# A change to a kernel

A Trainium2 kernel in raw Bass. Each change is traced through the code before it is run; then its result is given, and at the end why.

## The kernel

This version passes the check below. Parts that the changes do not touch are left out, as marked.

~~~python
from contextlib import ExitStack
import concourse.bass as bass
from concourse import mybir
ALU = mybir.AluOpType
ACT = mybir.ActivationFunctionType
AX = mybir.AxisListType
F32 = mybir.dt.float32
F16 = mybir.dt.float16
I32 = mybir.dt.int32
P = 128
LN_EPS = 1e-5
BN_EPS = 1e-5
WSCALE = 256.0
HSCALE = 16.0
W_BOUND = 120.0
H_BOUND = 2000.0
XSCALE = 2048.0
EPART = 125
W = 5
QUAD = 4
BPS = 2 * QUAD
STEPS = 10
GN = STEPS * BPS * W
SLOTS = 8
SPARE_ROWS = SLOTS * P
def ceil_div(a, b):
    return -(-a // b)
def chained(eng, sem):
    count = [0]
    def link(ins):
        count[0] += 1
        ins.then_inc(sem, 1)
        eng.wait_ge(sem, count[0])
    return link
def rsqrt(link, vec, r, root, var, t):
    link(vec.reciprocal(r, root))
    link(vec.scalar_tensor_tensor(out=t, in0=r, scalar=-0.5, in1=var, op0=ALU.mult, op1=ALU.mult))
    link(vec.tensor_tensor(t, t, r, ALU.mult))
    link(vec.scalar_tensor_tensor(out=r, in0=t, scalar=1.5, in1=r, op0=ALU.add, op1=ALU.mult))
def gnn_moe_kernel(nc, x, src, dst, eps, gw1, gb1, gw2, gb2, gamma, beta, rw, rb, ew1, eb1, ew2, eb2, out):
    N, D = x.shape
    E = src.shape[0]
    H = gw1.shape[1]
    NE, _, EH = ew1.shape
    T = ceil_div(N, P)
    LAST = N - (T - 1) * P
    KD = D // P
    KH = H // P
    EK = E // EPART
    GROUPS = ceil_div(N, GN)
    NP = GROUPS * GN
    BLOCKS = NP // W
    BC = ceil_div(BLOCKS, P)
    Z = T * W
    ZP = Z + 1
    CHUNKS = (N + NE * (P - 1)) // P
    TPP = T // (STEPS // 2)
    XG = 5
    XT = T // XG
    assert NP == T * P and D == 2 * P and EPART * EK == E and T % XG == 0 and QUAD * ZP <= 512
    DW = D + 1
    by_expert = nc.dram_tensor("by_expert", [CHUNKS * P, DW], F32, kind="Internal").ap()
    top = ExitStack()
    def sb(name, shape, dt, ctx=top):
        return ctx.enter_context(nc.sbuf_tensor(name, shape, dt))
    def psum(name, shape, dt, ctx):
        return ctx.enter_context(nc.psum_tensor(name, shape, dt))
    def sem(name, ctx):
        return ctx.enter_context(nc.semaphore(name))
    with top:
        ident = sb("ident", [P, P], F32)
        ones16 = sb("ones16", [P, P], F16)
        xt = sb("xt", [P, T, D], F32)
        xs = sb("xs", [P, T, DW], F32)
# ... lines 75 to 106 left out
        found = sb("found", [P, BC], F32, agg)
        dve, act_, pe_, pool_ = nc.vector, nc.scalar, nc.tensor, nc.gpsimd
        def gather_row(pool, c, gathered):
            for i, edges in enumerate((dst, src)):
                pool_.indirect_dma_start(
                    rows[:, c, i, :], None, edges.rearrange("(e a) -> e a", a=1),
                    bass.IndirectOffsetOnAxis(ap=idx[:, c:c + 1], axis=0)
                ).then_inc(gathered, 16)
        def turn_row(c, turned_ps):
            for i in range(2):
                last = pe_.transpose(turned_ps[:, i, c * P:(c + 1) * P], rowsf[:, c, i, :], ident[:])
            return last
        def unpack_rows(link, c0, c1, counted=None):
            n = (c1 - c0) * P
            s = slice(c0 * P, c1 * P)
            link(dve.tensor_scalar(ti[:, s], srcT[:, s], P - 1, None, ALU.bitwise_and))
            link(dve.tensor_copy(slo2[:, s], ti[:, s].unsqueeze(2).broadcast_to([P, n, 2])))
            link(dve.tensor_scalar(ti[:, s], srcT[:, s], P.bit_length() - 1, None, ALU.arith_shift_right))
            link(dve.tensor_tensor(f1[:, s], dstT[:, s], thr[:, s], ALU.subtract))
# ... lines 126 to 133 left out
            link(dve.scalar_tensor_tensor(out=f1[:, s], in0=f1[:, s], scalar=1.0, in1=f2[:, s],
                                          op0=ALU.add, op1=ALU.mult))
            link(dve.tensor_scalar(z2[:, s], f1[:, s].unsqueeze(2).broadcast_to([P, n, 2]), -1.0, None, ALU.add))
        BATCH = 4
        batches = [(t, min(BATCH, T - t)) for t in range(0, T, BATCH)]
        def turn_self(pe, i, selfT, self_turned, self_kept, xs_ready=None):
            t0, n = batches[i]
            if xs_ready is not None:
                pe.wait_ge(xs_ready, t0 + n)
            if i >= 1:
                pe.wait_ge(self_kept, KD * i)
            for k in range(KD):
                for j in range(n):
                    last = pe_.transpose(selfT[:, k, j * P:(j + 1) * P], xs[:, t0 + j, k * P:(k + 1) * P], ident[:])
            last.then_inc(self_turned, 1)
        def keep_self(act, i, selfT, self_turned, self_kept):
            t0, n = batches[i]
            act.wait_ge(self_turned, i + 1)
            for k in range(KD):
                act_.activation(hT[:, k, t0 * P:(t0 + n) * P], selfT[:, k, 0:n * P], ACT.Copy,
                                scale=selfw[:]).then_inc(self_kept, 1)
        class Pass:
            def __init__(self, tag, ctx):
                self.zoh = sb(f"zoh{tag}", [P, 2, BPS, ZP], F16, ctx)
                self.soh = sb(f"soh{tag}", [P, 2, BPS, P], F16, ctx)
                self.at = sb(f"at{tag}", [P, 2, T, GN], F16, ctx)
                self.build_ps = psum(f"build_ps{tag}", [P, 2, 2, 512], F32, ctx)
                self.h_ps = psum(f"h_ps{tag}", [P, 2, KD, 512], F32, ctx)
                names = ("onehots_ready", "built", "at_ready", "ax_done", "h_added")
                self.sems = [nc.alloc_semaphore(f"{n}{tag}") for n in names]
                self.s_oh, self.s_built, self.s_at, self.s_ax, self.s_h = self.sems
            def onehots(self, vec, step, u, wait):
                if wait:
                    vec.wait_ge(self.s_built, step - 1)
                for to, n, vals in ((self.zoh, ZP, z2), (self.soh, P, slo2)):
                    dve.tensor_tensor(
                        to[:, u].rearrange("p b (i two) -> p b i two", two=2),
                        iota16[:, 0:n].rearrange("p (i two) -> p i two", two=2).unsqueeze(1)
                        .broadcast_to([P, BPS, n // 2, 2]),
                        vals[:, bass.ds(step * BPS, BPS), :].unsqueeze(2).broadcast_to([P, BPS, n // 2, 2]),
                        ALU.is_equal).then_inc(self.s_oh, 1)
            def add(self, vec, g):
                vec.wait_ge(self.s_ax, g + 1)
                for k in range(KD):
                    cols = hT[:, k, g * GN:(g + 1) * GN]
                    dve.scalar_tensor_tensor(out=cols, in0=self.h_ps[:, g % 2, k, 0:GN], scalar=1.0 / XSCALE,
                                             in1=cols, op0=ALU.mult, op1=ALU.add).then_inc(self.s_h, 1)
            def vector_group(self, vec, g, self_kept=None):
                self.onehots(vec, g * STEPS, 0, g > 0)
                self.onehots(vec, g * STEPS + 1, 1, g > 0)
                if g == 2 and self_kept is not None:
                    vec.wait_ge(self_kept, KD * len(batches))
                if g >= 2:
                    self.add(vec, g - 2)
                with vec.Fori(1, STEPS // 2) as i:
                    self.onehots(vec, i * 2 + g * STEPS, 0, True)
                    self.onehots(vec, i * 2 + g * STEPS + 1, 1, True)
            def build(self, pe, step, u, wait):
                pe.wait_ge(self.s_oh, 2 * step + 2)
                if wait:
                    pe.wait_ge(self.s_at, 2 * step - 2)
                for b in range(BPS):
                    last = pe_.matmul(self.build_ps[:, u, b // QUAD, (b % QUAD) * ZP:(b % QUAD + 1) * ZP],
                                      self.soh[:, u, b, :], self.zoh[:, u, b, :], start=True, stop=True)
                last.then_inc(self.s_built, 1)
            def sums(self, g, t, start, stop):
                for k in range(KD):
                    for part in range(2):
                        last = pe_.matmul(
                            self.h_ps[:, g % 2, k, 0:GN],
                            xhl[:, bass.ds(t, 1), part, k * P:(k + 1) * P].rearrange("p a b -> p (a b)"),
                            self.at[:, g % 2, bass.ds(t, 1), :].rearrange("p a b -> p (a b)"),
                            start=start and part == 0, stop=stop and part == 1, skip_group_check=True)
                return last
            def pair(self, pe, g, i, first, final, split_ready=None, between=None):
# ... lines 209 to 225 left out
            def tensor_group(self, pe, g, split_ready=None):
                self.pair(pe, g, 0, True, False, split_ready)
                with pe.Fori(1, STEPS // 2 - 1) as i:
                    self.pair(pe, g, i, False, False, split_ready)
                self.pair(pe, g, STEPS // 2 - 1, False, True, split_ready)
            def keep(self, act, g, i, u):
                act.wait_ge(self.s_built, g * STEPS + 2 * i + u + 1)
                for q in range(2):
                    to = self.at[:, g % 2, :, bass.ds((2 * i + u) * BPS * W + q * QUAD * W, QUAD * W)]
                    fr = self.build_ps[:, u, q, 0:QUAD * ZP].rearrange("p (b z) -> p b z", z=ZP)[:, :, 0:Z]
                    act_.activation(to.rearrange("p t (b r) -> p b t r", r=W),
                                    fr.rearrange("p b (t r) -> p b t r", r=W), ACT.Copy).then_inc(self.s_at, 1)
            def scalar_group(self, act, g):
                if g >= 2:
                    act.wait_ge(self.s_ax, g - 1)
                with act.Fori(0, STEPS // 2) as i:
                    self.keep(act, g, i, 0)
                    self.keep(act, g, i, 1)
        with ExitStack() as ctx:
# ... lines 245 to 298 left out
            EARLY = 2
            def self_of(step):
                i = step - (STEPS - len(batches))
                return i if i >= 0 else None
            @block.sync
            def _(sp):
# ... lines 305 to 313 left out
                sp.dma_start(xt[0:LAST, T - 1, :], x[(T - 1) * P:N, :]).then_inc(s_x[XG - 1], 16)
                sp.dma_start(epsT[:], eps.rearrange("(a b) -> a b", a=1).broadcast_to([P, 1])).then_inc(s_eps, 16)
                for sbuf, dram in (
                    (w1[:], gw1.rearrange("(k p) h -> p k h", p=P)),
# ... lines 318 to 329 left out
            def _(pool):
                link = chained(pool, s_pool)
                pool_.iota(thr[:], [[W, BC * P]], base=0, channel_multiplier=0,
                           allow_small_or_imprecise_dtypes=True).then_inc(s_const, 1)
                pool_.memset(ones16[:], 1.0).then_inc(s_const, 1)
                pool_.memset(xt[:, T - 1, :], 0.0).then_inc(s_tail, 1)
                pool_.iota(thrc[:], [[W * P, BC]], base=0, channel_multiplier=W,
# ... lines 337 to 358 left out
            def _(pe):
                pe.wait_ge(s_hb, 1)
                pe.wait_ge(s_const, 3)
                for c in range(BC):
                    last = pe_.matmul(counts_ps[:, c:c + 1], heads_below[:, c * P:(c + 1) * P],
                                      ones16[0:EPART, 0:1], start=True, stop=True)
                last.then_inc(s_hc, 1)
                pe.wait_ge(s_late, 3)
# ... lines 367 to 371 left out
                def between(step):
                    if self_of(step) is not None:
                        turn_self(pe, self_of(step), selfT, s_selfT, s_self, s_xs)
# ... lines 375 to 380 left out
                pe.wait_ge(one.s_at, 2 * STEPS * GROUPS)
                pe_.matmul(one.build_ps[0:1, 0, 0, 0:1], foundp[:], ones32[:], start=True, stop=True)\
                   .then_inc(s_sum, 1)
                one.tensor_group(pe, GROUPS)
            @block.scalar
            def _(act):
                def keep_row(c):
                    act.wait_ge(s_rows[c], 32)
                    act_.activation(rowsf[:, c], rows[:, c], ACT.Copy).then_inc(s_rowsf, 1)
                    act.wait_ge(s_turned, c + 1)
                    s = slice(c * P, (c + 1) * P)
                    act_.activation(dstT[:, s], turned_ps[:, 0, s], ACT.Copy).then_inc(s_turnedk, 1)
                    act_.activation(srcT[:, s], turned_ps[:, 1, s], ACT.Copy).then_inc(s_turnedk, 1)
                def split(g):
                    act.wait_ge(s_xs, (g + 1) * XT)
                    act_.activation(xhl[:, g * XT:(g + 1) * XT, 0, :], xs[:, g * XT:(g + 1) * XT, 0:D],
                                    ACT.Copy).then_inc(s_hi, 1)
# ... lines 398 to 416 left out
            def _(vec):
                link = chained(vec, s_dve)
                def split_weights(j):
# ... lines 420 to 426 left out
                    elif what == 1:
                        vec.wait_ge(s_split, i + 1)
                        dve.scalar_tensor_tensor(out=lo, in0=w, scalar=WSCALE, in1=hi, op0=ALU.mult,
                                                 op1=ALU.subtract)
                    else:
                        for h in range(2):
                            dve.bn_stats(wst[:, 2 * i + h, :], w[:, h * (n // 2):(h + 1) * (n // 2)])
                def group_stats(g):
                    vec.wait_ge(s_x[g], 16 if g < XG - 1 else 32)
                    for t in range(g * XT, (g + 1) * XT):
                        dve.bn_stats(stats[:, t, :], xt[:, t, :]).then_inc(s_stats, 1)
# ... lines 438 to 466 left out
                def layernorm(a, b):
                    for t in range(a, b):
                        dve.tensor_scalar(xs[:, t, 0:D], xt[:, t, :], mv[:, t, 0:1], rstd[:, t:t + 1],
                                          ALU.subtract, ALU.mult).then_inc(s_xs, 1)
# ... lines 471 to 503 left out
        with nc.If(everything != E):
# ... lines 505 to 511 left out
                def _(pe):
                    for i in range(len(batches)):
                        turn_self(pe, i, selfT, s_selfT, s_self)
                @block.scalar
                def _(act):
                    for i in range(len(batches)):
                        keep_self(act, i, selfT, s_selfT, s_self)
                @block.vector
                def _(vec):
                    dve.memset(wanted[:], 0.0)
                    dve.memset(idx[:], 0)
                    dve.memset(counted[:], 1.0)
                @block.gpsimd
                def _(pool):
                    pool_.iota(edge_id[:], [[0, 1]], base=0, channel_multiplier=1,
                               allow_small_or_imprecise_dtypes=True)
            s_rows = nc.alloc_semaphore("rows_gathered_g")
            with nc.Fori(0, ceil_div(E, P)) as i:
                with ExitStack() as ctx:
                    turned_ps = psum("turned_ps_g", [P, 2, 1024], F32, ctx)
                    s_rowsf = nc.alloc_semaphore("rows_as_float_g")
                    s_turned = nc.alloc_semaphore("rows_turned_g")
                    s_dve = nc.alloc_semaphore("vector_chain_g")
                    with nc.Block() as block:
                        @block.gpsimd
                        def _(pool):
                            for c in range(BC):
                                gather_row(pool, c, s_rows)
                            pool.wait_ge(s_rows, (i + 1) * 32 * BC)
                        @block.tensor
                        def _(pe):
                            pe.wait_ge(s_rowsf, 1)
                            for c in range(BC):
                                last = turn_row(c, turned_ps)
                            last.then_inc(s_turned, 1)
                        @block.vector
                        def _(vec):
# ... lines 549 to 555 left out
                            link(dve.tensor_scalar(wanted[:], wanted[:], float(P), None, ALU.add))
                            link(dve.tensor_scalar(idx[:], wanted[:].broadcast_to([P, BC]), float(E - P), None,
                                                   ALU.min))
                            link(dve.tensor_scalar(skipped[:], wanted[:], float(E - P), 0.0, ALU.subtract, ALU.max))
# ... lines 560 to 566 left out
                        def _(vec):
                            for g in range(GROUPS):
                                again.vector_group(vec, g)
                            again.add(vec, GROUPS - 2)
                            again.add(vec, GROUPS - 1)
                        @block.tensor
                        def _(pe):
                            for g in range(GROUPS + 1):
                                again.tensor_group(pe, g)
                        @block.scalar
                        def _(act):
                            for g in range(GROUPS):
                                again.scalar_group(act, g)
# ... lines 580 to 584 left out
        EWC = KD * EH + D + 2
        ew = sb("ew", [P, NE, EWC], F32)
        C1, C2 = KD * EH, KD * EH + D
        with ExitStack() as ctx:
# ... lines 589 to 619 left out
            def _(pool):
                pool_.iota(nobody[:].rearrange("p (r i) -> p r i", i=SLOTS), [[0, CHUNKS // SLOTS], [P, SLOTS]], base=N,
                           channel_multiplier=1).then_inc(s_zeros, 1)
                pool_.memset(zeros[:], 0.0).then_inc(s_zeros, 1)
                pool.wait_ge(s_zeros, 2)
                pool_.memset(ew[EH:P, :, C1:EWC], 0.0).then_inc(s_ew0, 1)
                pool.wait_ge(s_ew0, 1)
                pool_.memset(ew[0:EH, :, C2:EWC], 0.0).then_inc(s_ew0, 1)
            @block.sync
            def _(sp):
# ... lines 630 to 636 left out
                pages_of = by_expert.rearrange("(c p) d -> p c d", p=P)
                sp.dma_start(pages_of[:, :, 0:D], zeros[:].unsqueeze(1).broadcast_to([P, CHUNKS, D]))\
                  .then_inc(s_zeroed, 16)
                sp.dma_start(pages_of[:, :, D], nobody[:].bitcast(F32), allow_slow_non_contiguous=True).then_inc(s_zeroed, 16)
                sp.dma_start(out[N:N + SPARE_ROWS, :].rearrange("(c p) d -> p c d", p=P),
                             zeros[:].unsqueeze(1).broadcast_to([P, SLOTS, D])).then_inc(s_zeroed, 16)
                sp.wait_ge(s_ew, 64)
                sp.wait_ge(s_zeroed, 48)
            PRODUCTS = ((0, 0), (0, 1), (1, 0))
            @block.tensor
            def _(pe):
                def up(g, u, wait):
                    pe.wait_ge(s_hlo, g + 1)
                    for m in range(KH):
                        if wait:
                            pe.wait_ge(s_relu, (g - 1) * KH + m + 1)
                        for k in range(KD):
                            for i, (a, b) in enumerate(PRODUCTS):
                                last = pe_.matmul(up_ps[:, m, 0:GN], w1s[:, a, k, m * P:(m + 1) * P],
                                                  hs[:, u, b, k, :], start=(k == 0 and i == 0),
                                                  stop=(k == KD - 1 and i == 2))
                        last.then_inc(s_up, 1)
                def down(g, u, wait):
                    if wait:
                        pe.wait_ge(s_kept, (g - 1) * KD)
                    for f in range(KD):
                        for m in range(KH):
                            if f == 0:
                                pe.wait_ge(s_hidlo, g * KH + m + 1)
                            for i, (a, b) in enumerate(PRODUCTS):
                                last = pe_.matmul(down_ps[:, u, f, 0:GN], w2s[:, a, m, f * P:(f + 1) * P],
                                                  hids[:, u, b, m, :], start=(m == 0 and i == 0),
                                                  stop=(m == KH - 1 and i == 2))
                        last.then_inc(s_down, 1)
# ... lines 671 to 682 left out
                pe.wait_ge(s_broken, 1)
                pe_.matmul(up_ps[0:1, 0, 0:1], brokenp[:], ones32[:], start=True, stop=True).then_inc(s_over, 1)
                down(GROUPS - 1, 1, True)
            @block.scalar
            def _(act):
                def high(g, u, wait):
                    if wait:
                        act.wait_ge(s_up, (g - 1) * KH)
                    act_.activation(hs[:, u, 0], hT[:, :, bass.ds(g * GN, GN)], ACT.Copy,
                                    scale=HSCALE).then_inc(s_hhi, 1)
# ... lines 693 to 696 left out
                    def high_part(m):
                        act.wait_ge(s_relu, g * KH + m + 1)
                        act_.activation(hids[:, u, 0, m, :], hid[:, u, m, :], ACT.Copy,
                                        scale=HSCALE).then_inc(s_hidhi, 1)
# ... lines 701 to 722 left out
            def _(vec):
                link = chained(vec, s_dve)
                def low(g, u):
                    vec.wait_ge(s_hhi, g + 1)
                    dve.scalar_tensor_tensor(out=hs[:, u, 1], in0=hT[:, :, bass.ds(g * GN, GN)], scalar=HSCALE,
                                             in1=hs[:, u, 0], op0=ALU.mult, op1=ALU.subtract).then_inc(s_hlo, 1)
                    for k in range(KD):
                        dve.bn_stats(hst[:, bass.ds(g * KD + k, 1), :].rearrange("p a b -> p (a b)"),
                                     hT[:, k, bass.ds(g * GN, GN)]).then_inc(s_stat, 1)
                def low_hid(g, u):
                    for m in range(KH):
                        vec.wait_ge(s_hidhi, g * KH + m + 1)
                        dve.scalar_tensor_tensor(out=hids[:, u, 1, m, :], in0=hid[:, u, m, :], scalar=HSCALE,
                                                 in1=hids[:, u, 0, m, :], op0=ALU.mult,
                                                 op1=ALU.subtract).then_inc(s_hidlo, 1)
                def keep(g, u, n):
                    for f in range(KD):
                        vec.wait_ge(s_down, g * KD + f + 1)
                        dve.tensor_scalar(yT[:, f, bass.ds(g * GN, GN)], down_ps[:, u, f, 0:GN],
                                          1.0 / (WSCALE * HSCALE), b2[:, f:f + 1], ALU.mult,
                                          ALU.add).then_inc(s_kept, 1)
                    for f in range(KD):
                        vec.wait_ge(s_kept, g * KD + f + 1)
                        dve.bn_stats(bstats[:, f, bass.ds(g, 1), :].rearrange("p a b -> p (a b)"),
                                     yT[:, f, bass.ds(g * GN, n)]).then_inc(s_stat, 1)
                def check_bounds():
                    NH = GROUPS * KD
# ... lines 750 to 762 left out
                    )):
                        to = breaks[:, 0:n[0] * (n[1] if len(n) > 1 else 1)]
                        if len(n) > 1:
                            to = to.rearrange("p (a b) -> p a b", b=n[1])
# ... lines 767 to 792 left out
        with nc.If(breaches != 0):
            nc.all_engine_barrier()
            with ExitStack() as ctx:
# ... lines 796 to 805 left out
                def _(pe):
                    def up(g, wait):
                        for m in range(KH):
                            if wait:
                                pe.wait_ge(s_relu, (g - 1) * KH + m + 1)
                            for k in range(KD):
                                last = pe_.matmul(up_ps[:, m, 0:GN], w1[:, k, m * P:(m + 1) * P],
                                                  hT[:, k, bass.ds(g * GN, GN)], start=(k == 0), stop=(k == KD - 1))
                            last.then_inc(s_up, 1)
                    def down(g, u, wait):
                        if wait:
                            pe.wait_ge(s_kept, (g - 1) * KD)
                        for f in range(KD):
                            for m in range(KH):
                                if f == 0:
                                    pe.wait_ge(s_relu, g * KH + m + 1)
                                last = pe_.matmul(down_ps[:, u, f, 0:GN], w2[:, m, f * P:(f + 1) * P],
                                                  hid[:, u, m, :], start=(m == 0), stop=(m == KH - 1))
                            last.then_inc(s_down, 1)
# ... lines 825 to 839 left out
                    def relu(g, u, wait):
                        if wait:
                            act.wait_ge(s_down, (g - 1) * KD)
                        for m in range(KH):
                            act.wait_ge(s_up, g * KH + m + 1)
                            act_.activation(hid[:, u, m, :], up_ps[:, m, 0:GN], ACT.Relu,
                                            bias=b1[:, m:m + 1]).then_inc(s_relu, 1)
# ... lines 847 to 852 left out
                def _(vec):
                    def keep(g, u, n):
                        for f in range(KD):
                            vec.wait_ge(s_down, g * KD + f + 1)
                            dve.tensor_scalar(yT[:, f, bass.ds(g * GN, GN)], down_ps[:, u, f, 0:GN], b2[:, f:f + 1],
                                              None, ALU.add).then_inc(s_kept, 1)
                        for f in range(KD):
                            vec.wait_ge(s_kept, g * KD + f + 1)
                            dve.bn_stats(bstats[:, f, bass.ds(g, 1), :].rearrange("p a b -> p (a b)"),
                                         yT[:, f, bass.ds(g * GN, n)]).then_inc(s_stat, 1)
# ... lines 863 to 866 left out
                    keep(GROUPS - 1, 1, N - (GROUPS - 1) * GN)
        onehot = sb("onehot", [P, T, NE], F16)
        row = sb("row", [P, T], I32)
        expert = sb("expert", [1, CHUNKS], I32)
        LB = 5
        NB = T // LB
        BN_ = LB * P
        HB = BN_ // 2
        UNITS = ceil_div(LB, 2)
        def unit_tiles(u):
            b, j = divmod(u, UNITS)
            return b * LB + 2 * j, min(2, LB - 2 * j)
        with ExitStack() as ctx:
# ... lines 880 to 898 left out
            upper = sb("upper", [P, P], F16, ctx)
            before = sb("before", [P, T + 1, NE], F16, ctx)
            picked = sb("picked", [P, 3, LB, NE], F32, ctx)
            per_token = sb("per_token", [P, 3, LB], F32, ctx)
# ... lines 903 to 926 left out
            m_ps = psum("m_ps", [P, 512], F32, ctx)
            pick_ps = m_ps[:, 0:3 * LB * NE].rearrange("p (a t e) -> p a t e", a=3, e=NE)
            count_ps = m_ps[0:NE, 480:481]
            page_ps = m_ps[0:NE, 484:485]
# ... lines 931 to 933 left out
            s_dve = sem("bn_chain", ctx)
# ... lines 935 to 952 left out
            s_oh = sem("onehot_ready", ctx)
            s_bef = sem("before_ready", ctx)
            s_count = sem("tokens_counted", ctx)
            s_new = sem("new_pages_known", ctx)
            s_first = sem("first_new_page_done", ctx)
            s_shift = sem("shifts_ready", ctx)
            s_shiftb = sem("shifts_broadcast", ctx)
            s_owned = sem("owned_ready", ctx)
# ... lines 961 to 963 left out
            s_id = sem("token_numbers_set", ctx)
            s_sum1 = sem("x1_stored", ctx)
            block = ctx.enter_context(nc.Block())
            @block.sync
            def _(sp):
                for b in range(NB):
                    sp.wait_ge(s_x1, (b + 1) * UNITS)
                    t0, t1 = b * LB, min((b + 1) * LB, T - 1)
                    sp.dma_start(out[t0 * P:t1 * P, :].rearrange("(t p) d -> p t d", p=P), xt[:, t0:t1, :])\
                      .then_inc(s_sum1, 16)
                sp.dma_start(out[(T - 1) * P:N, :], xt[0:LAST, T - 1, :]).then_inc(s_sum1, 16)
                sp.wait_ge(s_sum1, 16 * (NB + 1))
            @block.gpsimd
            def _(pool):
                pool_.iota(xs[:, :, D:DW].bitcast(I32), [[P, T], [1, 1]], base=0, channel_multiplier=1)\
                     .then_inc(s_id, 1)
                pool.wait_ge(s_id, 1)
                for to, pattern, base, mult in (
                    (down32[:], [[-1, NE]], NE, 0),
                    (full_at[:], [[P, T + 1]], 0, 0),
                    (page_id[:], [[1, CHUNKS]], 0, 0),
                    (eid[:], [[0, 1]], 0, 1),
                ):
                    pool_.iota(to, pattern, base=base, channel_multiplier=mult,
                               allow_small_or_imprecise_dtypes=True).then_inc(s_c, 1)
                pool_.affine_select(out=valid[:], in_=ones16[:, 0:NE], compare_op=ALU.is_gt, fill=0.0, base=LAST,
                                    pattern=[[0, NE]], channel_multiplier=-1).then_inc(s_c, 1)
                pool_.affine_select(out=upper[:], in_=ones16[:], compare_op=ALU.is_gt, fill=0.0, base=0,
                                    pattern=[[1, P]], channel_multiplier=-1).then_inc(s_c, 1)
                pool_.memset(ones_e[:], 1.0).then_inc(s_c, 1)
                pool_.memset(pages[:, 0:1], 0.0).then_inc(s_c, 1)
                pool_.memset(shifts[:, 0, 0:1], 0.0).then_inc(s_c, 1)
                pool_.memset(page_e[:], float(P)).then_inc(s_c, 1)
                pool.wait_ge(s_c, 10)
                pool_.affine_select(out=upper32[:], in_=ones_e[:], compare_op=ALU.is_gt, fill=0.0,
                                    base=0, pattern=[[1, NE]], channel_multiplier=-1).then_inc(s_c, 1)
                pool_.memset(before[:, 0, :], 0.0).then_inc(s_bef, 1)
                def count(b):
                    pool.wait_ge(s_oh, b + 1)
                    for t in range(b * LB, (b + 1) * LB):
                        pool.wait_ge(s_bef, t + 1)
                        pool_.tensor_tensor(before[:, t + 1, :], before[:, t, :], onehot[:, t, :],
                                            ALU.add).then_inc(s_bef, 1)
                def dispatch(b):
                    pool.wait_ge(s_row, b + 1)
                    for t in range(b * LB, (b + 1) * LB):
                        n = P if t < T - 1 else LAST
                        pool_.indirect_dma_start(
                            by_expert, bass.IndirectOffsetOnAxis(ap=row[0:n, t:t + 1], axis=0),
                            xs[0:n, t, :], None).then_inc(s_disp, 16)
                for b in range(NB - 1):
                    count(b)
                    if b >= 1:
                        dispatch(b - 1)
                dispatch(NB - 2)
                count(NB - 1)
                dispatch(NB - 1)
                pool.wait_ge(s_disp, 16 * T)
            @block.tensor
            def _(pe):
                def turn_y(u):
                    t0, n = unit_tiles(u)
                    pe.wait_ge(s_bn, KD * (u // UNITS) + 1 if u < UNITS else KD * (u // UNITS + 1) - 1)
                    if u < UNITS:
                        pe.wait_ge(s_bn0, 1)
                    if u >= 2:
                        pe.wait_ge(s_x1, u - 1)
                    for i in range(n):
                        for k in range(KD):
                            last = pe_.transpose(y_ps[:, u % 2, (i * KD + k) * P:(i * KD + k + 1) * P],
                                                 yT[:, k, (t0 + i) * P:(t0 + i + 1) * P], ident[:])
                    last.then_inc(s_yT, 1)
                def turn_x(u):
                    t0, n = unit_tiles(u)
                    pe.wait_ge(s_xn, t0 + n)
                    if u >= 2:
                        pe.wait_ge(s_xTk, u - 1)
                    for i in range(n):
                        for k in range(KD):
                            last = pe_.transpose(x_ps[:, u % 2, (i * KD + k) * P:(i * KD + k + 1) * P],
                                                 xs[:, t0 + i, k * P:(k + 1) * P], ident[:])
                    last.then_inc(s_xT, 1)
                def logits(b, i):
                    pe.wait_ge(s_xTk, b * UNITS + ceil_div((i + 1) * HB, 2 * P))
                    if b >= 1:
                        pe.wait_ge(s_lk, b)
                    for k in range(KD):
                        last = pe_.matmul(l_ps[:, i, 0:HB], rwT[:, k, :], xT[:, b % 2, k, i * HB:(i + 1) * HB],
                                          start=(k == 0), stop=(k == KD - 1))
                    if i == 1:
                        last.then_inc(s_l, 1)
                def turn_logits(b):
                    pe.wait_ge(s_lk, b + 1)
                    if b >= 1:
                        pe.wait_ge(s_oh, b)
                    for j in range(LB):
                        last = pe_.transpose(lt_ps[:, j * NE:(j + 1) * NE], lT[:, b % 2, j * P:(j + 1) * P],
                                             ident[0:NE, 0:NE])
                    last.then_inc(s_lT, 1)
                def count_tokens(b):
                    pe.wait_ge(s_oh, b + 1)
                    pe.wait_ge(s_bef, b * LB + 1)
                    if b >= 1:
                        pe.wait_ge(s_row, b)
                    pe_.matmul(count_ps, before[:, b * LB, :], ones16[:, 0:1], start=True, stop=False,
                               skip_group_check=True)
                    for t in range(b * LB, (b + 1) * LB):
                        last = pe_.matmul(count_ps, onehot[:, t, :], ones16[:, 0:1], start=False,
                                          stop=(t == (b + 1) * LB - 1), skip_group_check=True)
                    last.then_inc(s_count, 1)
                def first_new_page(b):
                    pe.wait_ge(s_new, b + 1)
                    pe_.matmul(page_ps, ones_e[:], pages[:, b:b + 1], start=True, stop=False, skip_group_check=True)
                    pe_.matmul(page_ps, upper32[:], new[:, b:b + 1], start=False, stop=True,
                               skip_group_check=True).then_inc(s_first, 1)
                def rank_and_shifts(b):
                    ts = slice(b * LB, (b + 1) * LB)
                    pe.wait_ge(s_bef, (b + 1) * LB)
                    pe.wait_ge(s_shift, b + 1)
                    pe_.matmul(pick_ps[:, 0], upper[:], onehot[:, ts, :], start=True, stop=False,
                               skip_group_check=True)
                    pe_.matmul(pick_ps[:, 0], ones16[:], before[:, ts, :], start=False, stop=False,
                               skip_group_check=True)
                    for i in range(3):
                        last = pe_.matmul(pick_ps[:, i], page_e[:],
                                          shift_diag[:, i, :].unsqueeze(1).broadcast_to([NE, LB, NE]),
                                          start=(i > 0), stop=True, skip_group_check=True)
                    last.then_inc(s_shiftb, 1)
                pe.wait_ge(s_c, 11)
                for u in range(UNITS):
                    turn_y(u)
                for b in range(NB):
                    ahead = range((b + 1) * UNITS, (b + 2) * UNITS) if b + 1 < NB else ()
                    for u in ahead[:-1]:
                        turn_y(u)
                    for u in range(b * UNITS, (b + 1) * UNITS):
                        turn_x(u)
                    if b >= 1:
                        count_tokens(b - 1)
                    for u in ahead[-1:]:
                        turn_y(u)
                    logits(b, 0)
                    if b == NB - 1:
                        first_new_page(b - 1)
                    logits(b, 1)
                    if b == NB - 1:
                        rank_and_shifts(b - 1)
                    turn_logits(b)
                    if 1 <= b < NB - 1:
                        first_new_page(b - 1)
                        rank_and_shifts(b - 1)
                count_tokens(NB - 1)
                first_new_page(NB - 1)
                rank_and_shifts(NB - 1)
                pe.wait_ge(s_row, NB)
                pe.wait_ge(s_owned, 1)
                pe_.matmul(total_ps, pages[:, NB:NB + 1], ones_e[:, 0:1], start=True, stop=True,
                           skip_group_check=True)
                pe_.matmul(expert_ps, eid[:], owned[:], start=True, stop=True, skip_group_check=True)\
                   .then_inc(s_exp, 1)
            @block.scalar
            def _(act):
                act.wait_ge(s_varB, 1)
                act_.activation(rootB[:], varB[:], ACT.Sqrt).then_inc(s_rootB, 1)
                act.wait_ge(s_scale, 1)
                def apply_bn(b):
                    for k in range(1 if b == 0 else KD):
                        cols = yT[:, k, b * BN_:(b + 1) * BN_]
                        act_.activation(cols, cols, ACT.Identity, bias=shiftB[:, k:k + 1],
                                        scale=scaleB[:, k:k + 1]).then_inc(s_bn, 1)
                def root(b):
                    act.wait_ge(s_var2, b + 1)
                    act_.activation(root2[:, b * LB:(b + 1) * LB], var2[:, b * LB:(b + 1) * LB],
                                    ACT.Sqrt).then_inc(s_root2, 1)
                def normalise(b):
                    act.wait_ge(s_r2, b + 1)
                    for t in range(b * LB, (b + 1) * LB):
                        act_.activation(xs[:, t, 0:D], xt[:, t, :], ACT.Identity, bias=nmr2[:, t:t + 1],
                                        scale=rstd2[:, t:t + 1]).then_inc(s_xn, 1)
                def keep_x(b):
                    for u in range(b * UNITS, (b + 1) * UNITS):
                        t0, n = unit_tiles(u)
                        act.wait_ge(s_xT, u + 1)
                        if b >= 2:
                            act.wait_ge(s_l, b - 1)
                        cols = xT[:, b % 2, :, (t0 - b * LB) * P:(t0 - b * LB + n) * P]
                        act_.activation(cols.rearrange("p k (i n) -> p i k n", n=P),
                                        x_ps[:, u % 2, 0:n * D].rearrange("p (i k n) -> p i k n", k=KD, n=P),
                                        ACT.Copy).then_inc(s_xTk, 1)
                def keep_logits(b):
                    act.wait_ge(s_l, b + 1)
                    if b >= 2:
                        act.wait_ge(s_lT, b - 1)
                    act_.activation(lT[:, b % 2, :].rearrange("p (i n) -> p i n", i=2), l_ps[:, :, 0:HB],
                                    ACT.Identity, bias=rbT[:]).then_inc(s_lk, 1)
# ... lines 1159 to 1173 left out
            def _(vec):
# ... lines 1175 to 1187 left out
                def residual(b):
                    def stats_of(u):
                        t0, n = unit_tiles(u)
                        vec.wait_ge(s_x1, u + 1)
                        for t in range(t0, t0 + n):
                            dve.bn_stats(st2[:, t, :], xt[:, t, :]).then_inc(s_st2, 1)
# ... lines 1194 to 1205 left out
                    vec.wait_ge(s_mv2, (b + 1) * LB)
                    ts = slice(b * LB, (b + 1) * LB)
                    dve.tensor_scalar(var2[:, ts], mv2[:, ts, 1], LN_EPS, None, ALU.add).then_inc(s_var2, 1)
                def rstd_of(b):
                    ts = slice(b * LB, (b + 1) * LB)
                    vec.wait_ge(s_root2, b + 1)
                    rsqrt(link, dve, rstd2[:, ts], root2[:, ts], var2[:, ts], tmp2[:, ts])
                    dve.scalar_tensor_tensor(out=nmr2[:, ts], in0=mv2[:, ts, 0], scalar=-1.0, in1=rstd2[:, ts],
                                             op0=ALU.mult, op1=ALU.mult).then_inc(s_r2, 1)
                def choose_start(b):
                    vec.wait_ge(s_lT, b + 1)
                    lg = lt_ps[:, 0:LB * NE].rearrange("p (t e) -> p t e", e=NE)
                    link(dve.tensor_reduce(lmax[:], lg, AX.X, ALU.max))
                    link(dve.tensor_tensor(is_max[:], lg, lmax[:].unsqueeze(2).broadcast_to([P, LB, NE]),
                                           ALU.is_ge))
                def choose(b):
                    down = down32[:].unsqueeze(1).broadcast_to([P, LB, NE])
                    link(dve.tensor_tensor(is_max[:], is_max[:], down, ALU.mult))
                    link(dve.tensor_reduce(lfirst[:], is_max[:], AX.X, ALU.max))
                    hits = dve.tensor_tensor(onehot[:, b * LB:(b + 1) * LB, :], down,
                                             lfirst[:].unsqueeze(2).broadcast_to([P, LB, NE]), ALU.is_equal)
                    if b < NB - 1:
                        hits.then_inc(s_oh, 1)
                    else:
                        link(hits)
                        dve.tensor_tensor(onehot[:, T - 1, :], onehot[:, T - 1, :], valid[:],
                                          ALU.mult).then_inc(s_oh, 1)
                def new_pages(b):
                    vec.wait_ge(s_count, b + 1)
                    link(dve.tensor_scalar(full[:], full_at[:], count_ps, 0.0, ALU.is_lt, ALU.add,
                                           accum_out=pages[:, b + 1:b + 2]))
                    dve.tensor_tensor(new[:, b:b + 1], pages[:, b + 1:b + 2], pages[:, b:b + 1],
                                      ALU.subtract).then_inc(s_new, 1)
                def shifts_of(b):
                    vec.wait_ge(s_first, b + 1)
                    old, limit, change = (shifts[:, b, i:i + 1] for i in range(3))
                    link(dve.tensor_tensor(new_shift[:, b:b + 1], page_ps, pages[:, b:b + 1], ALU.subtract))
                    link(dve.tensor_tensor(limit, old, pages[:, b:b + 1], ALU.add))
                    link(dve.tensor_tensor(change, new_shift[:, b:b + 1], old, ALU.subtract))
                    dve.tensor_tensor(shift_diag[:], ident[0:NE, 0:NE].unsqueeze(1).broadcast_to([NE, 3, NE]),
                                      shifts[:, b, :].unsqueeze(2).broadcast_to([NE, 3, NE]), ALU.mult)\
                       .then_inc(s_shift, 1)
                    link(dve.scalar_tensor_tensor(out=moved[:, b:b + 1], in0=new[:, b:b + 1], scalar=0.0,
                                                  in1=change, op0=ALU.is_gt, op1=ALU.mult))
                    link(dve.tensor_tensor(shifts[:, b + 1, 0:1], old, moved[:, b:b + 1], ALU.add))
                def place(b):
                    vec.wait_ge(s_shiftb, b + 1)
                    ts = slice(b * LB, (b + 1) * LB)
                    link(dve.tensor_tensor(picked[:], pick_ps, onehot[:, ts, :].unsqueeze(1)
                                           .broadcast_to([P, 3, LB, NE]), ALU.mult))
                    link(dve.tensor_reduce(per_token[:], picked[:], AX.X, ALU.add))
                    shifted, limit, change = (per_token[:, i, :] for i in range(3))
                    link(dve.tensor_tensor(beyond[:], shifted, limit, ALU.is_ge))
                    link(dve.tensor_tensor(beyond[:], beyond[:], change, ALU.mult))
                    dve.tensor_tensor(row[:, ts], shifted, beyond[:], ALU.add).then_inc(s_row, 1)
                vec.wait_ge(s_c, 11)
                residual(0)
# ... lines 1263 to 1283 left out
                link(dve.tensor_tensor(new_end[:], first_new[:], new[:], ALU.add))
                page = page_id[:].unsqueeze(1).broadcast_to([NE, NB, CHUNKS])
                link(dve.tensor_tensor(from_first[:], page, first_new[:].unsqueeze(2)
                                       .broadcast_to([NE, NB, CHUNKS]), ALU.is_ge))
                link(dve.tensor_tensor(to_end[:], page, new_end[:].unsqueeze(2).broadcast_to([NE, NB, CHUNKS]),
                                       ALU.is_lt))
                link(dve.tensor_tensor(from_first[:], from_first[:], to_end[:], ALU.mult))
# ... lines 1291 to 1295 left out
        PARTS = 4
        PART = SLOTS // PARTS
        WS = 4
        FIRST = ceil_div(NE, SLOTS) * SLOTS + SLOTS
        assert CHUNKS % SLOTS == 0 and FIRST < CHUNKS
        def run_pages(p0, p1, tag, ctx):
            NPG = p1 - p0
            RC = NPG // SLOTS
# ... lines 1304 to 1324 left out
            def _(pool):
                pool_.memset(hg[EH:EH + 1], 1.0).then_inc(s_one, 1)
                for q in range(p1 - p0):
                    i = q % SLOTS
                    pool.wait_ge(s_dk, 2 * (q + 1))
                    pool_.indirect_dma_start(
                        out, bass.IndirectOffsetOnAxis(ap=ids[:, i:i + 1], axis=0), og[:, i, :], None,
                        compute_op=ALU.add
                    ).then_inc(s_st[i], 16)
                for s in s_st:
                    pool.wait_ge(s, 16 * RC)
            @block.sync
            def _(sp):
                def load(r, h, later):
                    if later:
                        sp.wait_ge(s_dk, (r * SLOTS + (h + 1) * PART - SLOTS) * 2)
                    sp.dma_start(xg[:, h * PART:(h + 1) * PART, :],
                                 by_expert.rearrange("(q p) d -> p q d", p=P)
                                 [:, bass.ds(r * SLOTS + p0 + h * PART, PART), :]).then_inc(s_in[h], 16)
                for h in range(PARTS):
                    load(0, h, False)
                with sp.Fori(1, RC) as r:
                    for h in range(PARTS):
                        load(r, h, True)
            @block.tensor
            def _(pe):
                def turn(c, i, later):
                    if i % PART == 0:
                        pe.wait_ge(s_in[i // PART], (c - i) * (16 // SLOTS) + 16)
                    if later or i >= 2:
                        pe.wait_ge(s_tk, c - 1)
                    for k in range(KD):
                        last = pe_.transpose(t_ps[:, i % 2, k * P:(k + 1) * P],
                                             xg[:, i, 0:D].rearrange("p (d k) -> p k d", k=KD)[:, k, :], ident[:])
                    last.then_inc(s_t, 1)
                def up(c, i, later):
                    pe.wait_ge(s_tk, c + 1)
                    pe.wait_ge(s_wc, c + 1)
                    if later or i >= 2:
                        pe.wait_ge(s_uk, c - 1)
                    for k in range(KD):
                        last = pe_.matmul(u_ps[0:EH, i % 2, 0:P], wc[:, i % WS, k * EH:(k + 1) * EH],
                                          xgT[:, i % 2, k, :], start=(k == 0), stop=(k == KD - 1))
                    last.then_inc(s_u, 1)
                def down(c, i, later):
                    pe.wait_ge(s_uk, c + 1)
                    if later or i >= 2:
                        pe.wait_ge(s_dk, (c - 1) * 2)
                    pe_.matmul(d_ps[:, i % 2, 0:D], hg[:, i % 2, :], wc[0:EH + 1, i % WS, C1:C2], start=True,
                               stop=True).then_inc(s_d, 1)
                turn(0, 0, False)
# ... lines 1376 to 1393 left out
                def keep_turned(c, i, later):
                    act.wait_ge(s_t, c + 1)
                    if later or i >= 2:
                        act.wait_ge(s_u, c - 1)
                    act_.activation(xgT[:, i % 2].rearrange("p k n -> p (k n)"), t_ps[:, i % 2, 0:KD * P],
                                    ACT.Copy).then_inc(s_tk, 1)
                def relu(c, i, later):
                    act.wait_ge(s_u, c + 1)
                    if later or i >= 2:
                        act.wait_ge(s_d, c - 1)
                    act_.activation(hg[0:EH, i % 2, :], u_ps[0:EH, i % 2, 0:P], ACT.Relu,
                                    bias=wc[0:EH, i % WS, C2:C2 + 1]).then_inc(s_uk, 1)
# ... lines 1406 to 1417 left out
                def experts_of(r):
                    return nc.values_load_multi_w_load_instructions(
                        expert[0:1, bass.ds(r * WS + p0, WS)], engines=[mybir.EngineType.DVE], min_val=0,
                        max_val=NE - 1, skip_runtime_bounds_check_because="an expert is always one of the NE")[1]
                def fetch(e, c, i, later):
                    if later or i >= WS:
                        vec.wait_ge(s_d, c - WS + 1)
                    dve.tensor_copy(wc[:, i % WS, :], ew[:, bass.ds(e, 1), :].rearrange("p a n -> p (a n)"))\
                       .then_inc(s_wc, 1)
                def keep(c, i, later):
                    vec.wait_ge(s_d, c + 1)
                    if later:
                        vec.wait_ge(s_st[i], (c - i) * (16 // SLOTS))
                    dve.tensor_scalar(og[:, i, :], d_ps[:, i % 2, 0:D], 0.0, None, ALU.max).then_inc(s_dk, 1)
                    dve.tensor_copy(ids[:, i:i + 1], xg[:, i, D:DW].bitcast(I32)).then_inc(s_dk, 1)
# ... lines 1433 to 1438 left out
                def round_of(r):
                    for i in range(SLOTS):
                        if i % WS == 0:
                            es_ = experts_of(r * (SLOTS // WS) + i // WS)
                        fetch(es_[i % WS], r * SLOTS + i, i, True)
                        keep(r * SLOTS + i - 2, (i - 2) % SLOTS, True)
# ... lines 1445 to 1456 left out
_INS = ["x", "src", "dst", "L0_gnn_eps", "L0_gnn_W1", "L0_gnn_b1", "L0_gnn_W2", "L0_gnn_b2", "L0_gnn_gamma",
        "L0_gnn_beta", "L0_ffn_router_w", "L0_ffn_router_b", "L0_ffn_W1", "L0_ffn_b1", "L0_ffn_W2", "L0_ffn_b2"]
def kernel(**inputs):
# ... lines 1460 to 1465 left out
    for name in _INS:
        a = _np.ascontiguousarray(inputs[name])
        arrays[f"in_{name}_dram"] = a
        args.append(nc.dram_tensor(f"in_{name}_dram", a.shape, _mybir.dt.from_np(a.dtype), kind="ExternalInput").ap())
    nodes, width = arrays["in_x_dram"].shape
    args.append(nc.dram_tensor("out_dram", (nodes + SPARE_ROWS, width), _mybir.dt.float32,
# ... lines 1472 to 1476 left out
~~~

## The check

Each version is built for the chip and then run in the instruction-level simulator with its race detector on. The run must end, and the outputs must be finite and agree with the reference within bounds. A version can fail by a data race, a semaphore race, a deadlock, NaN or inf, wrong values, a read of memory that it has not written, or a refusal by the build. The simulator fills memory that was never written with NaN and refuses most reads of bytes that still belong to an earlier tile.

## Change 1, to the kernel above

~~~diff
--- before.py
+++ after.py
@@ -1016,7 +1016,6 @@
                     if b >= 1:
                         dispatch(b - 1)
                 dispatch(NB - 2)
-                count(NB - 1)
                 dispatch(NB - 1)
                 pool.wait_ge(s_disp, 16 * T)
             @block.tensor
@@ -1078,12 +1077,22 @@
                                skip_group_check=True).then_inc(s_first, 1)
                 def rank_and_shifts(b):
                     ts = slice(b * LB, (b + 1) * LB)
-                    pe.wait_ge(s_bef, (b + 1) * LB)
+                    if b < NB - 1:
+                        pe.wait_ge(s_bef, (b + 1) * LB)
                     pe.wait_ge(s_shift, b + 1)
                     pe_.matmul(pick_ps[:, 0], upper[:], onehot[:, ts, :], start=True, stop=False,
                                skip_group_check=True)
-                    pe_.matmul(pick_ps[:, 0], ones16[:], before[:, ts, :], start=False, stop=False,
-                               skip_group_check=True)
+                    if b < NB - 1:
+                        pe_.matmul(pick_ps[:, 0], ones16[:], before[:, ts, :], start=False, stop=False,
+                                   skip_group_check=True)
+                    else:
+                        pe_.matmul(pick_ps[:, 0], ones16[:],
+                                   before[:, b * LB, :].unsqueeze(1).broadcast_to([P, LB, NE]), start=False,
+                                   stop=False, skip_group_check=True)
+                        for j in range(LB - 1):
+                            pe_.matmul(pick_ps[:, 0, j + 1:LB], ones16[:],
+                                       onehot[:, b * LB + j, :].unsqueeze(1).broadcast_to([P, LB - 1 - j, NE]),
+                                       start=False, stop=False, skip_group_check=True)
                     for i in range(3):
                         last = pe_.matmul(pick_ps[:, i], page_e[:],
                                           shift_diag[:, i, :].unsqueeze(1).broadcast_to([NE, LB, NE]),
~~~

### Trace

1. The diff, hunk by hunk.
- Hunk 1, GpSimd stream: `count(NB - 1)` is removed. It touches `before[:, t + 1, :]` for the last batch, `s_oh`, `s_bef`, and the neighbours `dispatch(NB - 2)` and `dispatch(NB - 1)`.
- Hunk 2a, PE `rank_and_shifts`: `pe.wait_ge(s_bef, (b + 1) * LB)` is skipped for b = NB-1.
- Hunk 2b: for b = NB-1 the matmul over `before[:, ts, :]` becomes one matmul over a broadcast `before[:, b * LB, :]` plus LB-1 matmuls over broadcast `onehot` tiles into `pick_ps[:, 0, j + 1:LB]`, in the bank of `m_ps`.

2. Numbers. GN = 10·8·5 = 400, `NP == T * P`, TPP = T // 5 and `T % XG == 0`. The input shapes are not printed. T = 50 satisfies these: NP = 6400, 16 groups, ZP = 251. But `QUAD * ZP` = 1004 > 512 breaks the assert. T = 25 gives ZP = 126, 504 ≤ 512, NP = 3200 and 8 groups, which fits. So T = 25, LB = 5, NB = 5, and the last batch is b = 4, tiles 20..24. NE is not printed. `pick_ps` takes 15·NE columns below 480, so NE ≤ 32.

3. What goes with the removed `count(4)`: the wait `s_oh >= 5`, the waits `s_bef >= 21..25`, and five adds writing `before[:, 21..25]` that raised `s_bef` from 21 to 26. The count now runs as follows. The memset of `before[:, 0]` gives 1. `count(0)` writes slots 1..5 and gives 6. `count(2)` gives 16. `count(3)` writes slots 16..20 and gives 21, the final value. The write of slot s brings `s_bef` to s + 1.

4. Does any wait on `s_bef` ask for more than 21? `count_tokens(b)` waits for 5b + 1, which is 1, 6, 11, 16, 21. `rank_and_shifts(b)` for b = 0..3 waits for 5, 10, 15, 20. Pool's own waits end at t + 1 = 20. The former wait for 25 is skipped. Every printed wait is reachable. Vector lines 1263 to 1283 and 1291 to 1295 are left out, and the verdict does not rest on them.

5. Does anything read the slots 21..25 that are now never written? `count_tokens` reads slot 5b, at most 20. `rank_and_shifts(3)` reads slots 15..19, covered by `s_bef >= 20` (slot 19). `rank_and_shifts(4)` now reads slot 20 only. No printed line touches 21..25.

6. Is the new read of `before[:, 20, :]` ordered after Pool's write, with the wait gone? The PE tail is `count_tokens(NB - 1)`, `first_new_page(NB - 1)`, `rank_and_shifts(NB - 1)`. The first executes `pe.wait_ge(s_bef, b * LB + 1)` = 21 on the PE stream. Pool's increments are chained by `pool.wait_ge(s_bef, t + 1)`, so 21 can only be met by the completion of the add that writes slot 20. The later matmul issues behind that wait, and slot 20 is not written again.

7. Are the new reads of `onehot[:, 20..23]` ordered after `choose(4)`? `count_tokens(4)` holds `pe.wait_ge(s_oh, b + 1)` = 5. The fifth increment sits on the masking `tensor_tensor` of tile 24, which issues after `link(hits)` has waited for the write of tiles 20..24. Both writes are complete when the wait passes.

8. Does Pool lose an ordering by dropping `s_oh >= 5` and `s_bef >= 21`? `dispatch(3)` waits `s_row >= 4` and `dispatch(4)` waits `s_row >= 5`. They read `row` and `xs`, not `onehot` or `before`. `s_row >= 5` follows `place(4)`, which follows `s_shiftb >= 5`, which follows the PE waits of steps 6 and 7. Pool's last add is therefore seen complete by PE and, through that chain, by Pool before the block ends. Could the value 21 be met ambiguously? Only Pool increments `s_bef`. The memset's increment is awaited by the first add, and each add by the next. No cycle is added, because Pool only waits on less.

9. Values. The old operand for tile 20+j was `before[20+j]` = `before[20]` + the sum of `onehot[20..20+j-1]`, summed over partitions by `ones16`. The broadcast matmul adds the column sums of `before[20]` to all five tiles. Loop j = 0 adds `onehot[20]` to tiles 1..4 (shape [P, 4, NE]). j = 1 adds `onehot[21]` to tiles 2..4. j = 2 adds `onehot[22]` to tiles 3..4. j = 3 adds `onehot[23]` to tile 4 (shape [P, 1, NE]). Tile 0 gets nothing and tile 4 gets 20..23, matching the prefix sum. Input and output element counts agree at (4-j)·NE. All terms are small integers, exact in fp16 and in the fp32 sum.

10. Written-bits. The Trainium skill, "PSUM — Partial Sum Buffer", states that a first matmul clears the bits of the whole bank on its quadrants, and that later ones add where a bit is set and overwrite where it is clear. The `upper` matmul with `start=True` has 128 output partitions. It clears the bank's bits and sets columns 0..5·NE. All five new matmuls have `start=False` and fall inside those columns, so they add. The i = 0 `page_e` matmul adds next. The `start=True` matmuls for i = 1, 2 clear bits only after group 0 has finished. The Trainium skill, "TensorE: Matmul & The Clock Gate", states that matmuls start and end in program order, so no clear overtakes an add.

11. Bank conflicts. The added matmuls write `m_ps` after `s_shift >= 5`. Vector's reads of the bank before that are `count_ps` in `new_pages(4)` and `page_ps` in `shifts_of(4)`, both linked before the `s_shift` increment. `place(3)` finished its linked read before `s_row >= 4`, awaited in `count_tokens(4)`. The next reader, `place(4)`, waits `s_shiftb >= 5`. That increment stays on the last matmul, which completes after the added ones. The additions lie inside the old window.

12. Legality. The stationary `ones16` and the moving `before` and `onehot` are all F16 in SBUF, on 128 partitions. The output is fp32, contiguous, at most 160 columns, in one bank, starting on a 4-byte element. The moving pattern is partition, a zero step, then a unit step, so partitions come from dim 0 alone. The same form appears in the `shift_diag[...].unsqueeze(1).broadcast_to` matmul, there in another tensor. On zero steps for a 2-byte moving operand the Trainium skill does not say, so a small build risk remains. No allocation changes.

13. Weighing. No unreachable wait, unwritten read or wrong sum follows from the printed lines. The riskiest new access is the read of `before[:, b * LB, :]` without its own wait, closed by `pe.wait_ge(s_bef, b * LB + 1)` in `count_tokens(NB - 1)`. The residual risks are a build refusal of the broadcast or size-1 operand and the unseen vector lines. The version is expected to pass.

Verdict before the run: it passes the check (chance of passing: 90 in 100).

### Result

The version passed the check.

## Why change 1 passed

A near version failed with a data race:

~~~text
PsumBankConflict: PSUM bank conflict (core 0): DVE READ(m_ps) and the earlier PE WRITE(m_ps) both use PSUM bank 7, partitions 0-31, and nothing orders them: the earlier instruction is PE instruction #2102 and engine DVE is only synchronized with PE instructions through #2096.
Prior Instruction I-9258 :  PE Matmult out=[dt.float32@m_ps_set+128:[[512, 128], [1, 32]]] in=[dt.float16@onehot_set+736:[[800, 128], [1, 32]], dt.float16@ones16_set:[[128, 128], [1, 128]]] start_tensor_calc=False stop_tensor_calc=False tile_size=(128, 128) tile_position=(0, 0) 
[cut]
~~~

From that version to this one:

~~~diff
--- before.py
+++ after.py
@@ -1080,5 +1080,5 @@
                     if b < NB - 1:
                         pe.wait_ge(s_bef, (b + 1) * LB)
-                        pe.wait_ge(s_shift, b + 1)
+                    pe.wait_ge(s_shift, b + 1)
                     pe_.matmul(pick_ps[:, 0], upper[:], onehot[:, ts, :], start=True, stop=False,
                                skip_group_check=True)
@@ -1094,5 +1094,4 @@
                                        onehot[:, b * LB + j, :].unsqueeze(1).broadcast_to([P, LB - 1 - j, NE]),
                                        start=False, stop=False, skip_group_check=True)
-                        pe.wait_ge(s_shift, b + 1)
                     for i in range(3):
                         last = pe_.matmul(pick_ps[:, i], page_e[:],
~~~

The weakest place is the bank of `m_ps`. PE writes `pick_ps` on all 128 partitions, and DVE reads `count_ps` and `page_ps` on partitions 0-31 of the same bank. The Trainium skill, "PSUM — Partial Sum Buffer", gives the rule: two engines on one bank × quadrant collide even at disjoint columns.

The change dropped the `s_bef` wait for the last batch but kept `pe.wait_ge(s_shift, b + 1)` above the first matmul. `s_shift` rises on the `shift_diag` write, which issues after the linked read of `page_ps`. The read of `before[:, b * LB, :]` is covered by `pe.wait_ge(s_bef, b * LB + 1)`, which is 21, in `count_tokens(NB - 1)`.

In the near version the last batch waited on `s_shift` only after the new loop. I-9258 reads `onehot_set+736` (tile 23 × 32) and writes `m_ps_set+128` (tile 4), so it is the j = 3 matmul. The message does not name the DVE read. It is likely the `page_ps` read in `shifts_of`, which waits only on `s_first`. The gap from #2096 to #2102 is six, which fits the `upper` matmul, the `before` matmul and four loop matmuls.

By the skill page such an overlap raises `PSUM_COLLISION` and can return wrong data on a chip (not run).

The trace in hindsight. The forecast was right. One sentence is false: step 4 says that the verdict does not rest on the left-out Vector lines, but a wait there for `s_bef` above 21 would never pass. The other steps hold. Steps 6 and 11 decided it. Step 11 closed the bank window with `s_shift >= 5`, the wait that the near version moved. Step 13 ranked the `before` read as riskiest; the near run failed at the bank window instead.

Step 2 inferred T = 25 and bounded NE by 32; the message's stride of 800 and width of 32 confirm T = 25 and NE = 32. Step 4 in fact rested on left-out Vector lines not asking `s_bef` for more than 21, and the finished run settles that. The build accepted the broadcast F16 operands doubted in step 12; their behaviour on a chip is not run.

To carry over. When a change makes one wait conditional or adds matmuls to a PSUM bank that DVE also reads at other columns, check that the wait following DVE's last read of that bank still stands above the first matmul on every branch. A wait that appears to guard only one operand, as `s_shift` does for `shift_diag`, may also guard the bank.
